# A change to a kernel

A Trainium2 kernel in raw Bass. Each change is traced through the code before it is run; then its result is given, and at the end why.

## The inputs

The reference program's inputs, by name, type and shape:

~~~text
L0_attn_x: float32 [4, 1024, 128]
L0_attn_Wqkv: float32 [128, 384]
L0_attn_Wo: float32 [128, 128]
L0_attn_conv_w: float32 [128, 7]
L0_ffn_gate_W: float32 [128, 8]
L0_ffn_W1: float32 [8, 128, 64]
L0_ffn_b1: float32 [8, 64]
L0_ffn_W2: float32 [8, 64, 128]
L0_ffn_b2: float32 [8, 128]
L0_ffn_Ws1: float32 [128, 64]
L0_ffn_bs1: float32 [64]
L0_ffn_Ws2: float32 [64, 128]
L0_ffn_bs2: float32 [128]
L0_ffn_route_scale: float32 []
~~~

## The kernel

This version passes the check below. Parts that the changes do not touch are left out, as marked.

~~~python
from contextlib import ExitStack
import numpy as np
import concourse.bass as bass
from concourse import mybir
F32 = mybir.dt.float32
BF16 = mybir.dt.bfloat16
ALU = mybir.AluOpType
ACT = mybir.ActivationFunctionType
AX_X = mybir.AxisListType.X
P = 128
HEADS = 8
HD = P // HEADS
# ... lines 13 to 15 left out
T = 1024
NT = T // P
HALF = 512
TPH = HALF // P
# ... lines 20 to 23 left out
LOW = -1
TERMS = [128, 512, 256, 0, 1, 2, 4, 8, 16, 32, 64, LOW]
NM = len(TERMS)
M_LOW = TERMS.index(LOW)
M_128 = TERMS.index(128)
M_TILES = TERMS.index(512)
M_SHIFT = TERMS.index(1)
SHIFTS = TERMS[M_SHIFT:M_LOW]
NV = M_LOW
SLOTS, QUADS = 3, 4
POOL_PRODUCTS = ((1, 0), (1, 1), (2, 0))
TERM_BUFS = 4
# ... lines 36 to 39 left out
PSA_V_TOK, PSA_FK_TOK, PSA_SCORES, PSA_SCORES_T, PSA_X, PSA_K, PSA_Q, PSA_V = range(8)
PSA_AHEAD = 2 * 4
N_PRODUCTS = (4, 6, 8)
N_SOFTMAX_STEPS = 5
N_CONV_STEPS = 2 * TAPS - 1
N_FRONT = 3
N_HIDDEN = 4
X3, C4, LOGITS = range(N_FRONT)
N_GATE_STEPS = 24
def upto(b, per_batch, n):
# ... lines 50 to 57 stand in the diff
    def __init__(self, sem, per_batch):
        self.sem, self.per_batch = sem, per_batch
    def start(self, eng, b):
        self.eng, self.b, self.n = eng, b, 0
    def __call__(self, ins):
        self.n += 1
        ins.then_inc(self.sem, 1)
        self.eng.wait_ge(self.sem, upto(self.b, self.per_batch, self.n))
    def done(self):
        assert self.n == self.per_batch, (self.n, self.per_batch)
def block_kernel(nc, x, Wqkv, Wo, conv_w, gate_W, W1, b1, W2, b2, Ws1, bs1, Ws2, bs2, route_scale, out):
    B = x.shape[0]
    x_tok = x.rearrange("b (j p) c -> b p j c", p=P)
    out_tok = out.rearrange("b (j p) c -> b p j c", p=P)
    with ExitStack() as ctx:
# ... lines 73 to 81 left out
        head_sel = sb("head_sel", [P, HEADS])
        head_mask = sb("head_mask", [P, P])
        slot_sel = sb("slot_sel", [P, SLOTS, 32])
        ksum_sel = sb("ksum_sel", [P, 32])
        mask = sb("mask", [P, NT, NM, HEADS])
# ... lines 87 to 115 left out
        logit = sb("logit", [P, NT, NM, HEADS])
        top = sb("top", [P, NT, HEADS])
        prob = sb("prob", [P, NT, NM, HEADS])
        den = sb("den", [P, NT, HEADS])
        rden = sb("rden", [P, NT, HEADS])
        zden = sb("zden", [P, NT, HEADS])
        wgt = sb("wgt", [P, NT, NM, HEADS])
# ... lines 123 to 128 left out
        qexp, fqT = sb("qexp", [P, T]), sb("fqT", [P, T])
        ksum = sb("ksum", [P, 1])
        kv = sb("kv", [P, P])
        prods = sb("prods", [P, 2 * QUADS, T])
# ... lines 133 to 137 left out
        low_terms = space[:, n_terms:n_terms + T].rearrange("p (j c) -> p j c", c=P)
# ... lines 139 to 151 left out
        psG = psum("psG", [P, 2, HALF])
        psH = psum("psH", [P, HALF])
        psY = psum("psY", [P, HALF])
        psF = psum("psF", [P, 2, HALF])
# ... lines 156 to 168 left out
        kv_summed, kv_ready = sem("kv_summed"), sem("kv_ready")
        prod_ready, group_summed = sem("prod_ready"), sem("group_summed")
        logit_ready, prob_ready, softmax_step = sem("logit_ready"), sem("prob_ready"), sem("softmax_step")
        v_shifted, low_ready, low_used = sem("v_shifted"), sem("low_ready"), sem("low_used")
        pool_prod_ready = sem("pool_prod_ready")
        terms_ready, terms_summed = sem("terms_ready"), sem("terms_summed")
        conv_step, hT_ready, y_ready, yc_ready = sem("conv_step"), sem("hT_ready"), sem("y_ready"), sem("yc_ready")
        ss2_ready, x2_ready, ss3_ready, xn3_ready = sem("ss2_ready"), sem("x2_ready"), sem("ss3_ready"), sem("xn3_ready")
        front_full, front_free = sem("front_full"), sem("front_free")
        hidden_full, hidden_free = sem("hidden_full"), sem("hidden_free")
        gates_turned = sem("gates_turned")
        gate_spread, gated = sem("gate_spread"), sem("gated")
        gate_step, gT_ready, experts_summed = sem("gate_step"), sem("gT_ready"), sem("experts_summed")
        ss4_ready, out_ready = sem("ss4_ready"), sem("out_ready")
        softmax_chain = Chain(softmax_step, N_SOFTMAX_STEPS)
        conv_chain = Chain(conv_step, N_CONV_STEPS)
        def bank(tile):
            return tile // TPH, bass.ts(tile % TPH, P)
        def product(eng, s, q):
            off = TERMS[SLOTS * q + s]
            t0 = HALF if off == 512 else 0
            return eng.tensor_tensor(prods[:, QUADS * (s % 2) + q, t0:T], qT[:, t0:T],
                                     kT[:, PRE - off + t0:PRE - off + T], ALU.mult)
        def x2_of(u):
# ... lines 193 to 205 stand in the diff
        def _(sp):
            sp.dma_start(x_in[:], x_tok[0]).then_inc(x_in_ld, 16)
            sp.dma_start(wqkv[:], Wqkv).then_inc(wqkv_ld, 16)
            sp.dma_start(cw[:], conv_w).then_inc(conv_ld, 16)
            sp.dma_start(wo[:], Wo).then_inc(wo_ld, 16)
            sp.dma_start(x_res[:], x_tok[0]).then_inc(x_res_ld, 16)
            sp.wait_ge(w_zeroed, 2)
            sp.dma_start(w1[:, 0:EXPERTS * HID].rearrange("d (e h) -> d e h", e=EXPERTS),
                         W1.rearrange("e d h -> d e h")).then_inc(ffn_ld, 16)
# ... lines 215 to 223 left out
            sp.dma_start(rscale[:], route_scale.rearrange("(a n) -> a n", a=1).to_broadcast([P, 1])).then_inc(ffn_ld, 16)
# ... lines 225 to 230 left out
            def shift_v(b):
                sp.wait_ge(psA_free, freed(b, PSA_V_TOK, 1))
                for n, off in enumerate(SHIFTS):
                    sp.dma_start(v_shift[off:P, n], v_tok[0:P - off]).then_inc(v_shifted, 16)
                    sp.dma_start(v_shift[0:off, n, 1:NT], v_tok[P - off:P, 0:NT - 1]).then_inc(v_shifted, 16)
            def store(u):
                sp.wait_ge(out_ready, upto(u, TPH, TPH))
                tiles = slice(u % 2 * TPH, (u % 2 + 1) * TPH)
                sp.dma_start(out_tok[u // 2][:, tiles], y_out[:, tiles]).then_inc(out_stored[u % 2], 16)
            for b in range(B + 1):
                if b < B - 1:
                    load_next(b)
                if b < B:
# ... lines 244 to 246 left out
                if 1 <= b < B:
# ... lines 248 to 250 left out
            store(2 * B - 1)
            for half in range(2):
                sp.wait_ge(out_stored[half], upto(B, N_DMA, 0))
        N_FFN_LD = 16 * 12
        @block.gpsimd
        def _(pool):
# ... lines 257 to 266 left out
            def constants():
                nc.gpsimd.affine_select(out=head_sel[:], in_=head_sel[:], compare_op=ALU.is_ge, fill=0.0, base=0,
                                        pattern=[[-HD, HEADS]], channel_multiplier=1)
                v = head_mask[:].rearrange("p (h d) -> p h d", h=HEADS)
                nc.gpsimd.affine_select(out=v, in_=v, compare_op=ALU.is_ge, fill=0.0, base=0,
                                        pattern=[[-HD, HEADS], [0, HD]], channel_multiplier=1).then_inc(pool_set, 1)
                pool.wait_ge(pool_set, 2)
                nc.gpsimd.affine_select(out=head_sel[:], in_=head_sel[:], compare_op=ALU.is_ge, fill=0.0, base=HD - 1,
                                        pattern=[[HD, HEADS]], channel_multiplier=-1)
                nc.gpsimd.affine_select(out=v, in_=v, compare_op=ALU.is_ge, fill=0.0, base=HD - 1,
                                        pattern=[[HD, HEADS], [0, HD]], channel_multiplier=-1).then_inc(pool_set, 1)
                pool.wait_ge(pool_set, 3)
                for s in range(SLOTS):
                    nc.gpsimd.tensor_copy(slot_sel[:, s, HEADS * s:HEADS * s + HEADS], head_sel[:])
                nc.gpsimd.memset(kT[:, 0:PRE], 0.0)
                nc.gpsimd.memset(vT[:, 0:VPRE], 0.0).then_inc(consts_ready, 1)
            def more_constants():
                for m, off in enumerate(TERMS):
                    v = mask[:, :, m, :]
                    if off == LOW:
                        nc.gpsimd.memset(v, -BIG)
                    else:
                        nc.gpsimd.affine_select(out=v, in_=v, compare_op=ALU.is_ge, fill=-BIG, base=-off,
                                                pattern=[[P, NT], [0, HEADS]], channel_multiplier=1)
                for n, off in enumerate(SHIFTS):
# ... lines 292 to 301 left out
            def rstd_of(var, src, scale, rstd, step, value, cols):
                nc.gpsimd.tensor_scalar(var[:, cols], src, scale, EPS, ALU.mult, ALU.add).then_inc(step, 1)
                pool.wait_ge(step, value)
                return nc.gpsimd.tensor_tensor(rstd[:, cols], var[:, cols], neg_half[:, cols], ALU.pow)
            def ln1(b):
# ... lines 307 to 309 left out
                nc.gpsimd.tensor_scalar(neg_mean[:, b % 3, :], mv[:, :, 0], -1.0, 0.0, ALU.mult, ALU.add)
                rstd_of(var1, mv[:, :, 1], 1.0, rstd1, ln1_step, upto(b, 2, 1), slice(0, NT)).then_inc(ln1_step, 1)
                pool.wait_ge(ln1_step, upto(b, 2, 2))
                nc.gpsimd.tensor_tensor(nmr1[:], neg_mean[:, b % 3, :], rstd1[:], ALU.mult).then_inc(ln1_ready, 1)
            def products(b, slots):
                for s in slots:
                    if s == 1:
                        pool.wait_ge(psA_free, freed(b - 1, PSA_Q, 1))
                        pool.wait_ge(y_ready, upto(b, 2, 0))
                    else:
                        pool.wait_ge(group_summed, upto(b, 2, 1))
                    for q in range(QUADS):
                        if (s, q) in POOL_PRODUCTS:
                            product(nc.gpsimd, s, q).then_inc(pool_prod_ready, 1)
            def conv_start(b):
# ... lines 325 to 327 left out
                else:
                    pool.wait_ge(hT_ready, upto(b, 2, 0))
                conv_chain.start(pool, b)
                conv_chain(nc.gpsimd.tensor_scalar(convT[:], vT[:, VPRE:VPRE + T], cw[:, TAPS - 1:TAPS], 0.0,
                                                   ALU.mult, ALU.add))
            def conv_taps(b, shifts):
                for shift in shifts:
                    conv_chain(nc.gpsimd.tensor_scalar(tapT[:], vT[:, VPRE - shift:VPRE - shift + T],
                                                       cw[:, TAPS - 1 - shift:TAPS - shift], 0.0,
                                                       ALU.mult, ALU.add))
                    conv_chain(nc.gpsimd.tensor_tensor(convT[:], convT[:], tapT[:], ALU.add))
            def ln2(u):
                pool.wait_ge(ss2_ready, u + 1)
                cols = slice(u % 2 * TPH, (u % 2 + 1) * TPH)
                rstd_of(var2, ss2[:, cols], 1.0 / P, rstd2, ln2_step, u + 1, cols).then_inc(ln2_ready, 1)
            def ln3(u):
                pool.wait_ge(ss3_ready, u + 1)
                cols = slice(u % 2 * TPH, (u % 2 + 1) * TPH)
                rstd_of(var3, ss3[:, cols], 1.0 / P, rstd3, ln3_step, upto(u, 2, 1), cols).then_inc(ln3_step, 1)
                pool.wait_ge(ln3_step, upto(u, 2, 2))
                nc.gpsimd.tensor_tensor(nmr3[:, cols], neg_mean[:, u // 2 % 3, cols], rstd3[:, cols],
                                        ALU.mult).then_inc(ln3_ready, 1)
            def ln4(u):
                pool.wait_ge(ss4_ready, u + 1)
                cols = slice(u % 2 * TPH, (u % 2 + 1) * TPH)
                rstd_of(var4, ss4[:, cols], 1.0 / P, rstd4, ln4_step, u + 1, cols).then_inc(ln4_ready, 1)
            ln1(0)
            constants()
            more_constants()
            products(0, (1,))
            for b in range(B + 1):
                attn, ffn, more = b < B, b >= 1, b < B - 1
# ... lines 360 to 369 stand in the diff
                    conv_start(b)
                    conv_taps(b, range(1, TAPS))
                    conv_chain.done()
                if ffn and attn:
                    ln4(u0)
                if attn:
                    ln2(2 * b)
                if more:
# ... lines 378 to 385 stand in the diff
                    ln4(u0)
                    ln4(u1)
        @block.scalar
        def _(act):
            def copy(dst, src):
                return nc.scalar.activation(dst, src, ACT.Copy)
            def evacuate(b, use, half, dst):
                act.wait_ge(psA_full, filled(b, use, half))
                copy(dst, psA[:, half, :]).then_inc(psA_free, 1)
# ... lines 395 to 401 left out
            def keep_normed(b):
                act.wait_ge(yc_ready, upto(b, 2, 0))
                copy(xn_res[:], xn[:]).then_inc(xn_kept, 1)
            def evacuate_x(b):
                for half in range(2):
                    evacuate(b - 1, PSA_X, half, xnT[:, bass.ts(half, HALF)])
# ... lines 408 to 410 left out
            def evacuate_q(b):
                for half in range(2):
                    evacuate(b - 1, PSA_Q, half, qT[:, bass.ts(half, HALF)])
# ... lines 414 to 417 left out
            def features(b):
# ... lines 419 to 422 left out
                act.wait_ge(low_used, b)
                nc.scalar.activation(fqT[:], qT[:], ACT.Relu).then_inc(q_feat, 1)
# ... lines 425 to 431 left out
            def scores(b):
                for half in range(2):
                    evacuate(b, PSA_SCORES, half, scoresT[:, bass.ts(half, HALF)])
            def exponentials(b):
                act.wait_ge(logit_ready, upto(b, 1, 1))
                nc.scalar.activation(prob[:], logit[:], ACT.Exp, scale=float(HD) ** -0.5).then_inc(prob_ready, 1)
            def unit_tiles(u):
                return range(u % 2 * TPH, (u % 2 + 1) * TPH)
            def half_cols(u):
                return bass.ts(u % 2, HALF)
            def norm2(u):
                act.wait_ge(yc_ready, u + 1)
# ... lines 444 to 446 left out
            def norm3_squares(u):
                for n, j in enumerate(unit_tiles(u)):
# ... lines 449 to 458 left out
            def evacuate_x3(u):
                act.wait_ge(front_full, upto(u, N_FRONT, 1))
                copy(x3T[:, half_cols(u)], front(u, X3)).then_inc(front_free, 1)
            def gate_logits(u):
                act.wait_ge(front_full, upto(u, N_FRONT, 2))
                copy(gate_shared[:, half_cols(u)], front(u, C4)).then_inc(front_free, 1)
                act.wait_ge(front_full, upto(u, N_FRONT, 3))
# ... lines 466 to 469 left out
            def hidden(u, chunks):
                if u == 0:
                    act.wait_ge(ffn_ld, N_FFN_LD)
                for c in chunks:
                    act.wait_ge(hidden_full, upto(u, N_HIDDEN, c + 1))
                    nc.scalar.activation(hid[:, c, half_cols(u)], hidden_bank(u, c), ACT.Gelu,
                                         bias=b1c[:, c:c + 1]).then_inc(hidden_free, 1)
# ... lines 477 to 479 left out
            def gates_expert_major(u):
                act.wait_ge(gates_turned, u + 1)
                parts = psG[0:24, 1, :].bitcast(BF16)[:, 0:HALF]
                copy(gT[:], parts).then_inc(gT_ready, 1)
                copy(hid[0:24, 4, half_cols(u)], parts).then_inc(gT_ready, 1)
            def norm4(u):
                act.wait_ge(experts_summed, u + 1)
                y = outputs(u)
                for n, j in enumerate(unit_tiles(u)):
                    last = nc.scalar.activation(squares4[:, j, :], y[:, bass.ts(n, P)], ACT.Square, accum_out=ss4[:, j:j + 1])
# ... lines 490 to 496 left out
            for b in range(B + 1):
                attn, ffn, more = b < B, b >= 1, b < B - 1
                u0, u1 = 2 * b - 2, 2 * b - 1
                if attn:
# ... lines 501 to 504 left out
                    if ffn:
                        evacuate_x3(u0)
                    if ffn:
                        gate_logits(u0)
                    keep_normed(b)
                    if ffn:
# ... lines 511 to 513 left out
                    if ffn:
# ... lines 515 to 517 left out
                        gates_expert_major(u0)
# ... lines 519 to 522 left out
                    if ffn:
                        gate_logits(u1)
                    if more and b:
                        normalise1(b + 1)
                    if ffn:
                        hidden(u1, range(0, 2))
                        norm4(u0)
                    if more:
                        evacuate_x(b + 1)
                    if ffn:
                        hidden(u1, range(2, 4))
                        shared_hidden(u1)
                    if more:
# ... lines 536 to 539 left out
                    if ffn:
                        gates_expert_major(u1)
                    norm2(2 * b)
                    if not more:
# ... lines 544 to 546 left out
                    if more:
                        evacuate_v(b + 1)
                    if more and b:
                        features(b + 1)
                    if more:
# ... lines 552 to 556 left out
                        if ffn:
                            norm4(u1)
                else:
# ... lines 560 to 569 left out
                    gates_expert_major(u0)
                    hidden(u1, range(4))
                    shared_hidden(u1)
                    gates_expert_major(u1)
# ... lines 574 to 576 left out
        def _(dve):
# ... lines 578 to 591 left out
            def centre_weights():
# ... lines 593 to 599 left out
                nc.vector.tensor_scalar(row_mean[:], row_mean[:], 1.0 / P, None, ALU.mult).then_inc(w_means, 1)
                dve.wait_ge(w_means, 2)
                nc.vector.tensor_scalar(wo[:], wo[:], row_mean[:, 0:1], None, ALU.subtract)
                nc.vector.tensor_tensor(w2[:], w2[:], row_mean[:, 1:1 + CH].unsqueeze(2).to_broadcast([P, CH, P]),
                                        ALU.subtract).then_inc(w_centred, 1)
            def key_features(b):
                dve.wait_ge(k_feat, upto(b, 1, 1))
                nc.vector.scalar_tensor_tensor(out=fkT[:], in0=kexp[:], scalar=1.0, in1=fkT[:], op0=ALU.min,
                                               op1=ALU.add, accum_out=ksum[:]).then_inc(fk_ready, 1)
            def query_features(b):
# ... lines 610 to 628 stand in the diff
                pz = psA[:].rearrange("p a (j r) -> p (a j) r", r=P)
                z0 = 32 * (M_LOW // SLOTS) + HEADS * (M_LOW % SLOTS)
                nc.vector.tensor_scalar(zden[:], pz[:, :, z0:z0 + HEADS], 1e-6, None, ALU.add)
                for half in range(2):
                    ins = nc.vector.tensor_tensor(
                        logit[:, half * TPH:(half + 1) * TPH].rearrange("p j (q s) h -> p (j q) (s h)", s=SLOTS),
                        psA[:, half, :].rearrange("p (r c) -> p r c", c=32)[:, :, 0:SLOTS * HEADS],
                        mask[:, half * TPH:(half + 1) * TPH].rearrange("p j (q s) h -> p (j q) (s h)", s=SLOTS),
                        ALU.add)
                    ins.then_inc(scores_read, 1)
                dve.wait_ge(scores_read, upto(b, 2, 2))
                softmax_chain(nc.vector.tensor_reduce(top[:], logit[:].rearrange("p j m h -> p j h m"), AX_X, ALU.max))
                nc.vector.tensor_tensor(logit[:], logit[:], top[:].unsqueeze(2).to_broadcast([P, NT, NM, HEADS]),
                                        ALU.subtract).then_inc(logit_ready, 1)
            def softmax_weights(b):
                dve.wait_ge(prob_ready, upto(b, 1, 1))
                softmax_chain(nc.vector.tensor_reduce(den[:], prob[:].rearrange("p j m h -> p j h m"), AX_X, ALU.add))
                softmax_chain(nc.vector.reciprocal(rden[:], den[:]))
                softmax_chain(nc.vector.tensor_tensor(wgt[:], prob[:],
                                                      rden[:].unsqueeze(2).to_broadcast([P, NT, NM, HEADS]),
                                                      ALU.mult))
# ... lines 650 to 659 stand in the diff
                    dve.wait_ge(v_shifted, upto(b, N_SHIFT_DMA, N_SHIFT_DMA))
                if j >= TERM_BUFS:
                    dve.wait_ge(terms_summed, upto(b, NT, j - TERM_BUFS + 1))
                n = 1 + min(j // 2, 2)
                def term(m0, m1, src):
                    w = wgt[:, j, m0:m1, :].unsqueeze(3).to_broadcast([P, m1 - m0, HEADS, HD])
                    dst = terms[:, j % TERM_BUFS, m0:m1, :].rearrange("p m (h d) -> p m h d", d=HD)
                    return nc.vector.tensor_tensor(dst, src.rearrange("p m (h d) -> p m h d", d=HD), w, ALU.mult)
                if n > 1:
                    term(M_TILES + 3 - n, M_TILES + 3, v_tok[:, j - 2 * (n - 1):j + 1:2, :])
                else:
                    term(M_TILES + 2, M_TILES + 3, v_tok[:, j:j + 1, :])
                beside(0)
                if j >= 1:
                    term(M_128, M_128 + 1, v_tok[:, j - 1:j, :])
                beside(1)
                term(M_SHIFT, M_LOW, v_shift[:, :, j, :]).then_inc(terms_ready, 1)
                beside(2)
            def add_conv(b, half):
                dve.wait_ge(terms_summed, upto(b, NT, TPH * (half + 1)))
                dve.wait_ge(conv_step, upto(b, N_CONV_STEPS, N_CONV_STEPS))
                cols = bass.ts(half, HALF)
                nc.vector.tensor_tensor(hT[:, cols], psH[:], convT[:, cols], ALU.add).then_inc(hT_ready, 1)
            def add_normed(b, half):
                dve.wait_ge(y_ready, upto(b, 2, half + 1))
                dve.wait_ge(xn_kept, upto(b, 1, 1))
# ... lines 686 to 692 stand in the diff
                if 0 < b < B - 1:
                    dve.wait_ge(out_ready, upto(u - 1, TPH, 0))
# ... lines 695 to 700 stand in the diff
                m1, c1, m2, c2, msum, mrec = (t[:] for t in gmax)
                tt, ts, red = nc.vector.tensor_tensor, nc.vector.tensor_scalar, nc.vector.tensor_reduce
                rec, copy = nc.vector.reciprocal, nc.vector.tensor_copy
                def spread(t):
                    return t.unsqueeze(2).to_broadcast(bc)
                for n in steps:
                    if n == 0:
                        dve.wait_ge(front_free, upto(u, N_FRONT, 3))
                    if n or u:
                        dve.wait_ge(gate_step, upto(u, N_GATE_STEPS, n))
                    if n == 0:
                        ins = ts(den_, gexp[:], 1.0, None, ALU.add)
                    elif n == 1:
                        ins = rec(sig, den_)
                    elif n == 2:
                        ins = ts(score, sig, rscale[:], None, ALU.mult)
                    elif n == 3:
                        ins = red(m1, score, AX_X, ALU.max)
                    elif n == 4:
                        ins = tt(eq, score, spread(m1), ALU.is_equal)
                    elif n == 5:
                        ins = tt(cand, eq, first_pref[:], ALU.mult)
                    elif n == 6:
                        ins = red(c1, cand, AX_X, ALU.max)
                    elif n == 7:
                        ins = tt(one1, cand, spread(c1), ALU.is_equal)
                    elif n == 8:
                        ins = nc.vector.scalar_tensor_tensor(out=rest, in0=one1, scalar=-BIG, in1=score,
                                                             op0=ALU.mult, op1=ALU.add)
                    elif n == 9:
                        ins = red(m2, rest, AX_X, ALU.max)
                    elif n == 10:
                        ins = tt(eq, rest, spread(m2), ALU.is_equal)
                    elif n == 11:
                        ins = tt(cand, eq, first_pref[:], ALU.mult)
                    elif n == 12:
                        ins = red(c2, cand, AX_X, ALU.max)
                    elif n == 13:
                        ins = tt(one2, cand, spread(c2), ALU.is_equal)
                    elif n == 14:
                        ins = tt(both, one1, one2, ALU.add)
                    elif n == 15:
                        ins = tt(both, both, score, ALU.mult)
                    elif n == 16:
                        ins = tt(msum, m1, m2, ALU.add)
                    elif n == 17:
                        ins = rec(mrec, msum)
                    elif n == 18:
                        ins = tt(g, both, spread(mrec), ALU.mult)
                    elif n == 19:
# ... lines 751 to 753 left out
                    elif n == 20:
                        ins = tt(rest, g, gparts[:, :, 0, :], ALU.subtract)
                    elif n == 21:
                        ins = copy(gparts[:, :, 1, :], rest)
                    elif n == 22:
                        ins = tt(cand, rest, gparts[:, :, 1, :], ALU.subtract)
                    else:
                        ins = copy(gparts[:, :, 2, :], cand)
                    ins.then_inc(gate_step, 1)
            def gate_hidden(u, chunks):
                cols = bass.ts(u % 2, HALF)
                for c in chunks:
                    dve.wait_ge(gate_spread, upto(u, 4, c + 1))
                    nc.vector.tensor_tensor(hid[:, c, cols], hid[:, c, cols], psG[:, c % 2, :],
                                            ALU.mult).then_inc(gated, 1)
            def finish(u):
                if u >= 2:
                    dve.wait_ge(out_stored[u % 2], upto(u // 2, N_DMA, 0))
                dve.wait_ge(ln4_ready, u + 1)
                for n in range(TPH):
                    j = u % 2 * TPH + n
                    y = outputs(u)[:, bass.ts(n, P)]
                    nc.vector.scalar_tensor_tensor(out=y_out[:, j, :], in0=y, scalar=rstd4[:, j:j + 1],
                                                   in1=x2_of(u)[:, j, :], op0=ALU.mult, op1=ALU.add).then_inc(out_ready, 1)
            stats(0)
            dve.wait_ge(consts_ready, 1)
            dve.wait_ge(zeros_set, 1)
            for b in range(B + 1):
                attn, ffn, more = b < B, b >= 1, b < B - 1
                u0, u1 = 2 * b - 2, 2 * b - 1
                if attn:
                    products(b, 0)
                    if b == 0:
                        key_features(0)
                    query_features(b)
                    if more:
                        stats(b + 1)
                if b == 0:
# ... lines 792 to 808 stand in the diff
                    softmax_weights(b)
                    weigh_low(b)
                    for j in range(NT):
                        def two_gate_steps(n):
                            if ffn and j < TPH:
                                gates(u1, range(2 * (3 * j + n), 2 * (3 * j + n + 1)))
                        weigh(b, j, two_gate_steps)
                        if ffn:
                            if j == 3:
                                finish(u0)
# ... lines 819 to 824 left out
                    residual(2 * b)
                    add_conv(b, 1)
                    if more:
                        key_features(b + 1)
                    add_normed(b, 1)
                else:
                    gates(u0, range(0, 24))
                    gates(u1, range(0, 24))
                    gate_hidden(u0, range(0, 4))
                    finish(u0 - 1)
                    gate_hidden(u1, range(0, 4))
                    finish(u0)
                    finish(u1)
        @block.tensor
        def _(pe):
            def claim_psA(b, use, half):
                if use == PSA_X:
                    if b >= 0:
                        pe.wait_ge(scores_read, upto(b, 2, half + 1))
                elif use == PSA_V_TOK:
                    pe.wait_ge(psA_free, freed(b - 1, PSA_V, half))
                else:
                    pe.wait_ge(psA_free, freed(b, use - 1, half))
            def turn(b, use, src, later_half=None):
                for j in range(NT):
                    h, cols = bank(j)
                    if j == TPH and later_half:
                        pe.wait_ge(*later_half)
                    if j % TPH == 0:
                        claim_psA(b, use, h)
                    ins = pe.transpose(psA[:, h, cols], src(j), ident[:])
                    if j % TPH == TPH - 1:
                        ins.then_inc(psA_full, 1)
            def project(b, use, part):
                for half in range(2):
                    claim_psA(b, use, half)
                    pe.matmul(psA[:, half, :], wqkv[:, bass.ts(part, P)], xnT[:, bass.ts(half, HALF)],
# ... lines 862 to 873 left out
            def token_major_fk(b):
                pe.wait_ge(fk_ready, upto(b, 1, 1))
                turn(b, PSA_FK_TOK, lambda j: fkT[:, bass.ts(j, P)])
            def linear_state(b, first):
                if not first:
                    pe.wait_ge(yc_ready, upto(b, 2, 0))
                pe.wait_ge(psA_free, freed(b, PSA_FK_TOK, 1))
                for j in range(NT):
                    ins = pe.matmul(psY[:, 0:P], fk_tok[:, j, :], v_tok[:, j, :], start=(j == 0), stop=(j == NT - 1))
                ins.then_inc(kv_summed, 1)
            def sum_heads(b, s):
                pe.wait_ge(prod_ready, upto(b, N_PRODUCTS[2], N_PRODUCTS[s]))
                if s:
                    pe.wait_ge(pool_prod_ready, upto(b, len(POOL_PRODUCTS), s + 1))
                if s == 2:
                    pe.wait_ge(fq_ready, upto(b, 1, 1))
                    pe.wait_ge(kv_ready, upto(b, 1, 1))
                for half in range(2):
                    if s == 0:
                        claim_psA(b, PSA_SCORES, half)
                    cols = bass.ts(half, HALF)
                    for q in range(QUADS):
                        off = TERMS[SLOTS * q + s]
                        none = off == 512 and half == 0
                        if none:
                            continue
                        low = off == LOW
                        ins = pe.matmul(psA[32 * q:32 * q + 32, half, :], ksum_sel[:] if low else slot_sel[:, s, :],
                                        fqT[:, cols] if low else prods[:, QUADS * (s % 2) + q, cols],
                                        start=(s == 0), stop=(s == 2))
                    if s == 2:
                        ins.then_inc(psA_full, 1)
                if s < 2:
                    ins.then_inc(group_summed, 1)
# ... lines 908 to 923 stand in the diff
                for m in live:
                    ins = pe.matmul(dst, terms[:, j % TERM_BUFS, m, :], ident[:], is_transpose=True,
                                    start=False, stop=(m == live[-1]))
                ins.then_inc(terms_summed, 1)
            def output(b, half):
                pe.wait_ge(hT_ready, upto(b, 2, half + 1))
                if half:
                    pe.wait_ge(yc_ready, upto(b, 2, 1))
                elif b:
                    pe.wait_ge(out_ready, upto(2 * b - 1, TPH, 0))
                for j in range(TPH * half, TPH * (half + 1)):
                    ins = pe.matmul(psY[:, bass.ts(j % TPH, P)], hT[:, bass.ts(j, P)], wo[:], start=True, stop=True)
                ins.then_inc(y_ready, 1)
            def unit_tiles(u):
                return range(u % 2 * TPH, (u % 2 + 1) * TPH)
            def half_cols(u):
                return bass.ts(u % 2, HALF)
            def turn_x3(u):
                if u == 2 * B - 2:
                    pe.wait_ge(hT_ready, 2 * B)
# ... lines 944 to 950 stand in the diff
                ins.then_inc(front_full, 1)
# ... lines 952 to 961 stand in the diff
                pe.wait_ge(front_free, upto(u, N_FRONT, 2))
                for n, j in enumerate(unit_tiles(u)):
                    ins = pe.transpose(front(u, LOGITS)[:, bass.ts(n, EXPERTS)], gate_shared[0:EXPERTS, bass.ts(j, P)],
                                       ident[0:EXPERTS, 0:EXPERTS])
                ins.then_inc(front_full, 1)
            def hidden(u, chunks):
                for c in chunks:
                    if c >= 2 or u >= 2 * B - 2:
                        pe.wait_ge(hidden_free, upto(u, N_HIDDEN, c - 1))
                    else:
# ... lines 972 to 979 stand in the diff
                dst = psG[0:24, 1, :].bitcast(BF16)
                for n in range(TPH):
                    ins = pe.transpose(dst[:, bass.ts(n, P)], gparts[:, n].rearrange("p a e -> p (a e)"), identb[:])
# ... lines 983 to 988 stand in the diff
                        pe.wait_ge(gated, upto(u, 4, c - 1))
                    pe.matmul(psG[:, c % 2, :], gate_sel[:, c, :], gT[:], start=True, stop=True).then_inc(gate_spread, 1)
            def experts_out(u):
                if u >= 2 * B - 3:
# ... lines 993 to 1003 stand in the diff
                pe.wait_ge(gated, upto(u, 4, 4))
                for n, j in enumerate(unit_tiles(u)):
                    for c in range(CH):
                        ins = pe.matmul(dst[:, bass.ts(n, P)], hid[:, c, bass.ts(j, P)], w2[:, c, :],
                                        start=(c == 0), stop=(c == CH - 1))
                ins.then_inc(experts_summed, 1)
            pe.wait_ge(ident_ready, 1)
            pe.wait_ge(wqkv_ld, 16)
            turn_x(0)
            project_k(0)
            project_q(0)
            project_v(0)
            for b in range(B + 1):
                attn, ffn, more = b < B, b >= 1, b < B - 1
                u0, u1 = 2 * b - 2, 2 * b - 1
                if attn:
# ... lines 1020 to 1031 stand in the diff
                        turn_logits(u0)
                    sum_heads(b, 1)
                    if ffn:
                        hidden(u0, range(0, 2))
                    sum_heads(b, 2)
# ... lines 1037 to 1051 stand in the diff
                        project_k(b + 1)
                        project_q(b + 1)
                    if ffn:
                        experts_out(u0)
                    for j in range(NT):
                        if ffn:
# ... lines 1058 to 1064 stand in the diff
                            if j == 1 and b:
                                turn_x(b + 1)
                            if j == 3 and b:
                                project_k(b + 1)
                            if j == 4 and b:
                                project_q(b + 1)
                            if j == 6:
                                project_v(b + 1)
                        sum_terms(b, j)
                        if j == TPH:
                            output(b, 0)
                    output(b, 1)
                    if more:
                        token_major_v(b + 1)
                        token_major_fk(b + 1)
                    if ffn:
                        experts_out(u1)
                else:
                    turn_x3(u0)
                    gate_logits(u0)
                    turn_logits(u0)
                    hidden(u0, range(0, 2))
# ... lines 1087 to 1099 stand in the diff
_INS = ['L0_attn_x', 'L0_attn_Wqkv', 'L0_attn_Wo', 'L0_attn_conv_w', 'L0_ffn_gate_W', 'L0_ffn_W1', 'L0_ffn_b1',
        'L0_ffn_W2', 'L0_ffn_b2', 'L0_ffn_Ws1', 'L0_ffn_bs1', 'L0_ffn_Ws2', 'L0_ffn_bs2', 'L0_ffn_route_scale']
def kernel(**inputs):
    import concourse.bacc as bacc
    from concourse.bass_utils import run_bass_kernel_spmd
    nc = bacc.Bacc("TRN2", target_bir_lowering=False, num_devices=1)
    arrays, args = {}, []
    for name in _INS:
        a = np.ascontiguousarray(inputs[name])
        if a.ndim == 0:
# ... lines 1110 to 1117 left out
~~~

## The check

Each version is built for the chip and then run in the instruction-level simulator with its race detector on. The run must end, and the outputs must be finite and agree with the reference within bounds. A version can fail by a data race, a semaphore race, a deadlock, NaN or inf, wrong values, a read of memory that it has not written, or a refusal by the build. The simulator fills memory that was never written with NaN and refuses most reads of bytes that still belong to an earlier tile.

## Change 1, to the kernel above

~~~diff
--- before.py
+++ after.py
@@ -50,8 +50,8 @@
     return b * per_batch + n
 def filled(b, use, half):
     return upto(b, N_PSA_FULL, PSA_AHEAD + 2 * use + half + 1)
-def psF_fill(u, use):
-    return upto(u // 2, 2 * (N_FRONT + N_HIDDEN) + 1, (N_FRONT + N_HIDDEN) * (u % 2) + use)
+def psF_bank(u, use):
+    return upto(u, N_FRONT + N_HIDDEN, use) % 2
 def freed(b, use, half):
     return upto(b, N_PSA_FREE, PSA_AHEAD + 2 * (use - (use > PSA_SCORES_T)) + half + 1)
 class Chain:
@@ -193,13 +193,13 @@
             return x2[:] if u < 2 * B - 2 else qexp[:].rearrange("p (j c) -> p j c", c=P)
         def front(u, use):
             if u < 2 * B - 2:
-                return psF[:, psF_fill(u, use) % 2, :]
+                return psF[:, psF_bank(u, use), :]
             return psY[:] if use == C4 else psH[:]
         def hidden_bank(u, c):
-            return psF[:, psF_fill(u, N_FRONT + c) % 2, :]
+            return psF[:, psF_bank(u, N_FRONT + c), :]
         def outputs(u):
             if u < 2 * B - 3:
-                return psF[:, psF_fill(u, N_FRONT + N_HIDDEN) % 2, :] if u % 2 else psY[:]
+                return psG[:, 0, :] if u % 2 else psY[:]
             return psA[:, u % 2, :]
         block = ctx.enter_context(nc.Block())
         @block.sync
@@ -360,10 +360,12 @@
                 u0, u1 = 2 * b - 2, 2 * b - 1
                 if ffn:
                     ln2(u1)
+                if attn:
+                    products(b, (2,))
+                if 2 <= b < B:
+                    ln4(u0 - 1)
                 if more:
                     ln1(b + 1)
-                if attn:
-                    products(b, (2,))
                 if ffn and attn:
                     ln3(u1)
                 if attn:
@@ -378,8 +380,6 @@
                     products(b + 1, (1,))
                 if attn:
                     ln3(2 * b)
-                if ffn and more:
-                    ln4(u1)
                 if not attn:
                     ln3(u1)
                     ln4(u0 - 1)
@@ -610,19 +610,22 @@
                 dve.wait_ge(q_feat, upto(b, 1, 1))
                 nc.vector.scalar_tensor_tensor(out=fqT[:], in0=qexp[:], scalar=1.0, in1=fqT[:], op0=ALU.min,
                                                op1=ALU.add).then_inc(fq_ready, 1)
-            def products(b, s):
+            def products(b, s, beside=lambda n: None):
                 if s == 0:
                     dve.wait_ge(psA_free, freed(b - 1, PSA_Q, 1))
                 if s == 2:
                     dve.wait_ge(group_summed, upto(b, 2, 1))
-                for q in range(QUADS):
-                    if TERMS[SLOTS * q + s] != LOW and (s, q) not in POOL_PRODUCTS:
-                        product(nc.vector, s, q).then_inc(prod_ready, 1)
-            def linear_state(b):
+                mine = [q for q in range(QUADS) if TERMS[SLOTS * q + s] != LOW and (s, q) not in POOL_PRODUCTS]
+                for n, q in enumerate(mine):
+                    product(nc.vector, s, q).then_inc(prod_ready, 1)
+                    beside(n)
+            def linear_state(b, beside):
                 dve.wait_ge(fk_ready, upto(b, 1, 1))
                 nc.vector.tensor_scalar(ksum_sel[:, 16:16 + HEADS], head_sel[:], ksum[:], None, ALU.mult)
+                beside(0)
                 dve.wait_ge(kv_summed, upto(b, 1, 1))
                 nc.vector.tensor_tensor(kv[:], psY[:, 0:P], head_mask[:], ALU.mult).then_inc(kv_ready, 1)
+                beside(1)
             def softmax_logits(b):
                 dve.wait_ge(psA_full, filled(b, PSA_SCORES_T, 1))
                 softmax_chain.start(dve, b)
@@ -650,10 +653,12 @@
                 softmax_chain(nc.vector.reciprocal(wgt[:, :, M_LOW, :], zden[:]))
             def weigh_low(b):
                 dve.wait_ge(low_ready, upto(b, 1, 1))
-                w = wgt[:, :, M_LOW, :].unsqueeze(3).to_broadcast([P, NT, HEADS, HD])
-                ins = nc.vector.tensor_tensor(low_terms.rearrange("p j (h d) -> p j h d", d=HD),
-                                              psG[:].rearrange("p a (j h d) -> p (a j) h d", h=HEADS, d=HD),
-                                              w, ALU.mult)
+                for half, src in enumerate((psH, psY)):
+                    tiles = slice(half * TPH, (half + 1) * TPH)
+                    w = wgt[:, tiles, M_LOW, :].unsqueeze(3).to_broadcast([P, TPH, HEADS, HD])
+                    ins = nc.vector.tensor_tensor(low_terms[:, tiles].rearrange("p j (h d) -> p j h d", d=HD),
+                                                  src[:].rearrange("p (j h d) -> p j h d", h=HEADS, d=HD),
+                                                  w, ALU.mult)
                 ins.then_inc(low_used, 1)
             def weigh(b, j, beside):
                 if j == 0:
@@ -686,7 +691,7 @@
                 tiles = slice(half * TPH, (half + 1) * TPH)
                 nc.vector.tensor_tensor(yc[:, tiles, :], psY[:].rearrange("p (j c) -> p j c", c=P),
                                         xn_res[:, tiles, :], ALU.add).then_inc(yc_ready, 1)
-            def residual(u):
+            def residual(u, beside=lambda n: None):
                 b, half = u // 2, u % 2
                 dve.wait_ge(x_res_ld, upto(b, N_DMA, 16))
                 dve.wait_ge(ln2_ready, u + 1)
@@ -695,6 +700,7 @@
                 for j in range(half * TPH, (half + 1) * TPH):
                     nc.vector.scalar_tensor_tensor(out=x2_of(u)[:, j, :], in0=yc[:, j, :], scalar=rstd2[:, j:j + 1],
                                                    in1=x_res[:, j, :], op0=ALU.mult, op1=ALU.add).then_inc(x2_ready, 1)
+                    beside(j % TPH)
             def gates(u, steps):
                 bc = [P, TPH, EXPERTS]
                 den_, sig, score, eq, cand, one1, rest, one2, both, g = (t[:] for t in gtmp)
@@ -792,17 +798,22 @@
                     centre_weights()
                 if attn:
                     products(b, 1)
-                    if b >= 2:
-                        finish(u0 - 1)
+                def gate_step_of(u, first):
+                    def beside(n):
+                        if attn and ffn:
+                            gates(u, (first + n,))
+                    return beside
+                if attn and b >= 2:
+                    finish(u0 - 1)
                 if ffn:
-                    residual(u1)
+                    residual(u1, gate_step_of(u0, 0))
                 if attn:
-                    products(b, 2)
-                    linear_state(b)
+                    products(b, 2, gate_step_of(u0, 4))
+                    linear_state(b, gate_step_of(u0, 6))
                     if b == 0:
                         dve.wait_ge(consts_ready, 2)
                     if ffn:
-                        gates(u0, range(0, 24))
+                        gates(u0, range(8, 24))
                     softmax_logits(b)
                     if ffn:
                         gate_hidden(u0, range(0, 4))
@@ -908,16 +919,19 @@
             def turn_scores(b):
                 turn(b, PSA_SCORES_T, lambda j: scoresT[:, bass.ts(j, P)])
             def low(b):
+                pe.wait_ge(kv_ready, b + 1)
                 if b:
-                    pe.wait_ge(gated, upto(b, 8, -4))
+                    pe.wait_ge(hT_ready, 2 * b)
                 for j in range(NT):
-                    h, cols = bank(j)
-                    ins = pe.matmul(psG[:, h, cols], fqT[:, bass.ts(j, P)], kv[:], start=True, stop=True)
+                    dst = (psY if j // TPH else psH)[:, bass.ts(j % TPH, P)]
+                    ins = pe.matmul(dst, fqT[:, bass.ts(j, P)], kv[:], start=True, stop=True)
                 ins.then_inc(low_ready, 1)
             def sum_terms(b, j):
                 pe.wait_ge(terms_ready, upto(b, NT, j + 1))
-                if j % TPH == 0 and (b or j):
-                    pe.wait_ge(hT_ready, upto(b, 2, j // TPH))
+                if j == 0:
+                    pe.wait_ge(low_used, b + 1)
+                elif j == TPH:
+                    pe.wait_ge(hT_ready, upto(b, 2, 1))
                 dst = psH[:, bass.ts(j % TPH, P)]
                 pe.matmul(dst, low_terms[:, j, :], ident[:], is_transpose=True, start=True, stop=False)
                 live = [m for m in range(NV) if TERMS[m] < P or TERMS[m] // P <= j]
@@ -944,7 +958,7 @@
                 elif u == 2 * B - 1:
                     pe.wait_ge(front_free, upto(u, N_FRONT, 0))
                 elif u:
-                    pe.wait_ge(hidden_free, upto(u, N_HIDDEN, -(u % 2)))
+                    pe.wait_ge(hidden_free, upto(u, N_HIDDEN, -1))
                 pe.wait_ge(xn3_ready, u + 1)
                 for n, j in enumerate(unit_tiles(u)):
                     ins = pe.transpose(front(u, X3)[:, bass.ts(n, P)], xn3[:, j, :], ident[:])
@@ -952,10 +966,8 @@
             def gate_logits(u):
                 if u == 2 * B - 2:
                     pe.wait_ge(yc_ready, 2 * B)
-                elif u < 2 * B - 2 and u % 2:
+                elif u < 2 * B - 2 and u:
                     pe.wait_ge(hidden_free, upto(u, N_HIDDEN, 0))
-                elif u < 2 * B - 2 and u:
-                    pe.wait_ge(out_ready, upto(u, TPH, 0))
                 pe.wait_ge(front_free, upto(u, N_FRONT, 1))
                 pe.matmul(front(u, C4), w1[:, 4 * P:5 * P], x3T[:, half_cols(u)], start=True, stop=True).then_inc(front_full, 1)
             def turn_logits(u):
@@ -972,8 +984,7 @@
                         pe.wait_ge(front_free, upto(u, N_FRONT, c + 2))
                     pe.matmul(hidden_bank(u, c), w1[:, bass.ts(c, P)], x3T[:, half_cols(u)],
                               start=True, stop=True).then_inc(hidden_full, 1)
-            def gates_expert_major(u, low_of):
-                pe.wait_ge(low_used, low_of + 1)
+            def gates_expert_major(u):
                 if u:
                     pe.wait_ge(gated, upto(u, 4, 0))
                 pe.wait_ge(gate_step, upto(u, N_GATE_STEPS, N_GATE_STEPS))
@@ -983,6 +994,8 @@
                 ins.then_inc(gates_turned, 1)
             def spread_gates(u, chunks):
                 for c in chunks:
+                    if c == 0 and u % 2 == 0 and 0 < u < 2 * B - 2:
+                        pe.wait_ge(out_ready, upto(u, TPH, 0))
                     if c < 2:
                         pe.wait_ge(gT_ready, upto(u, 2, c + 1))
                     else:
@@ -993,11 +1006,8 @@
                     pe.wait_ge(scores_read, 2 * B)
                     if u == 2 * B - 1:
                         pe.wait_ge(out_ready, upto(u - 1, TPH, 0))
-                elif u % 2:
-                    pe.wait_ge(hidden_free, upto(u, N_HIDDEN, 3))
-                else:
-                    pe.wait_ge(kv_ready, u // 2 + 2)
-                    pe.wait_ge(yc_ready, u + 2)
+                elif u % 2 == 0:
+                    pe.wait_ge(low_used, u // 2 + 2)
                 dst = outputs(u)
                 pe.wait_ge(hidden_free, upto(u, N_HIDDEN, 4))
                 pe.wait_ge(gT_ready, upto(u, 2, 2))
@@ -1020,12 +1030,10 @@
                     if b == 0:
                         token_major_v(b)
                         token_major_fk(b)
-                    if ffn:
-                        turn_x3(u0)
-                    if b == 0:
                         pe.wait_ge(consts_ready, 1)
                     sum_heads(b, 0)
                     if ffn:
+                        turn_x3(u0)
                         gate_logits(u0)
                     linear_state(b, b == 0)
                     if ffn:
@@ -1037,15 +1045,15 @@
                     if ffn:
                         hidden(u0, range(2, 4))
                     turn_scores(b)
-                    if ffn:
-                        gates_expert_major(u0, b - 1)
+                    low(b)
+                    if ffn:
                         turn_x3(u1)
+                        gates_expert_major(u0)
                         spread_gates(u0, range(2))
                         gate_logits(u1)
                         spread_gates(u0, range(2, 4))
                         turn_logits(u1)
                         hidden(u1, range(0, 2))
-                    low(b)
                     if b == 0:
                         pe.wait_ge(w_centred, 1)
                         turn_x(b + 1)
@@ -1058,7 +1066,7 @@
                             if j == 2:
                                 hidden(u1, range(2, 4))
                             if j == 4:
-                                gates_expert_major(u1, b)
+                                gates_expert_major(u1)
                             if j in (5, 6):
                                 spread_gates(u1, range(2 * (j - 5), 2 * (j - 4)))
                         if more:
@@ -1087,13 +1095,13 @@
                     turn_x3(u1)
                     gate_logits(u1)
                     turn_logits(u1)
-                    gates_expert_major(u0, b - 1)
+                    gates_expert_major(u0)
                     hidden(u0, range(2, 4))
                     spread_gates(u0, range(0, 2))
                     hidden(u1, range(0, 2))
                     spread_gates(u0, range(2, 4))
                     hidden(u1, range(2, 4))
-                    gates_expert_major(u1, b - 1)
+                    gates_expert_major(u1)
                     spread_gates(u1, range(0, 4))
                     experts_out(u0)
                     experts_out(u1)
~~~

### Trace

1. Hunks in diff order.
 - Helpers: `psF_bank` replaces `psF_fill`; `outputs` of odd u moves from psF to `psG[:, 0, :]`.
 - Pool: `products(b, (2,))` goes before `ln1(b + 1)`; `ln4` of odd units moves from the end of a trip to the next trip.
 - DVE: `products`, `linear_state` and `residual` take gate steps beside them; `weigh_low` reads psH and psY; `finish(u0 - 1)` is hoisted out of an `if`.
 - PE: `low` writes psH/psY, with new waits there and in `sum_terms`, `turn_x3`, `gate_logits`, `spread_gates` and `experts_out`; `gates_expert_major` loses its `low_used` wait; `turn_x3(u0)`, `low(b)` and `turn_x3(u1)` move.

2. psF banks: is each fill held until the second fill before it has been read? The bank is (7u+use)%2. The PE order is X3, C4, LOGITS, hidden 0..3, unit after unit.
 - X3 of u follows hidden c=2 of u-1 in its bank, which needs `hidden_free` 4u-1. The new line waits for exactly that.
 - C4 follows hidden c=3, so 4u, and that is waited for. LOGITS needs front_free 3u+1 and waits for 3u+2.
 - Hidden 0 and 1 wait `c + 2`, so 3u+2 and 3u+3, covering C4 and LOGITS. Hidden 2 and 3 wait `c - 1`, covering hidden 0 and 1.

3. The boundary u=2B-2 differs, because front uses psH/psY there. Hidden c=0 takes bank (7u+3)%2 = 1. For u-1, c=3 has fill 7u-1, also bank 1. The wait is only `upto(u, 4, -1)` = 4u-1, while c=3 frees at 4u. Is that a PSUM race? `experts_out(2B-3)` stands earlier on PE and waits `hidden_free, upto(u, N_HIDDEN, 4)` = 4(2B-3)+4 = 4(2B-2). PE has therefore already passed 4u, and the suspicion falls. c=1 takes bank 0, last used by c=2, also covered.

4. psG bank 0 now holds odd outputs. `experts_out(u1)` waits `gated, upto(u, 4, 4)`, so the DVE reads of both psG banks are over. The next writer of bank 0 is `spread_gates(u0)` c=0 in the next trip. With B large, u=2 waits out_ready 8, which is `finish(1)` complete; `finish` follows `ln4`, which follows Act's `norm4`. The last such u is 2B-4, waiting 4(2B-4), which is `finish(2B-5)`. For u=2B-2 the preceding odd output is in psA, so no wait is needed. `gates_expert_major` writes bank 1, a different bank from the output, and waits `gated` 4u. Losing `low_used` there is harmless because `low` no longer touches psG.

5. psH. `low(b)` waits hT_ready 2b, so `add_conv(b-1, 1)` has read the bank. `sum_terms(b, 0)` waits low_used b+1, after `weigh_low` has read both banks; j=4 waits hT_ready 2b+1. At b=0, `low(0)` is the first user. For u=2B-2, `turn_x3` waits hT_ready 2B. All covered.

6. psY. `linear_state(b)` writes columns 0:P after yc_ready 2b. `low(b)` waits kv_ready b+1, after the DVE read into `kv`. `experts_out(u0)` waits low_used u0//2+2 = b+1: for u=0, b=1, that is 2. `output(b, 0)` waits out_ready 4(2b-1), meaning `finish(2b-2)`. At b=0, `sum_terms(0, 0)` has already waited low_used 1. Each matmul of `low` is `start=True, stop=True` on its own columns, so the cleared bits of the bank, as the Trainium skill's PSUM page gives them, damage nothing.

7. `weigh_low` shapes: `low_terms[:, tiles]` is [P,4,128], viewed [P,4,8,16]; psH and psY are 512 columns as [P,4,8,16]; w is the same. There is one PSUM input, the other being SBUF. `low_used` is incremented once, on the last of two DVE instructions. Old `low_terms` reads ended before hT_ready 2b, through terms_summed.

8. Gate steps: `residual` gives n=0..3, so steps 0..3. For s=2 the terms are 256, 2, 16, LOW; q=0 is Pool's, `mine`=[1,2], so steps 4, 5. `linear_state` gives 6, 7, then `range(8, 24)`. All 24 are present in order. At b=B the callback does nothing and `range(0, 24)` runs. At b=0, ffn is false.

9. Can step 0 inside `residual(u1)` deadlock? It waits front_free 3u0+3. PE reaches `turn_logits(u0)` after `sum_heads(b, 0)` (prod_ready from the earlier `products(b, 0)`), `turn_x3(u0)`, `gate_logits(u0)`, and `linear_state(b)` (yc_ready 2b, issued last trip). None needs a later DVE instruction. Act's `evacuate_x3(u0)` and `gate_logits(u0)` stand near the top of its trip, before `keep_normed`. Lines 501 to 504 are left out; squares of u1 there would need `x2_ready` of all tiles. Nothing printed puts them there.

10. PE now does `turn_x3(u1)` before `gates_expert_major(u0)`. It needs xn3 of u1 from Act. Act's `gates_expert_major(u0)` waits `gates_turned`. A cycle exists only if Act normalises u1 after that call; lines 515 to 517 and 519 to 522 are left out, so the printed text does not settle it. Pool's `ln3(u1)` needs only squares of u1, whose x2 comes from `residual(u1)`, ahead of the softmax. No printed cycle.

11. Pool: `products(b, (2,))` waits group_summed 2b+1, from `sum_heads(b, 0)`, which needs no Pool work later than it except constants already set. `ln4(u0 - 1)` runs for b=2..B-1, units 1..2B-5, and b=B keeps 2B-3: each odd unit once, in order with the even ones. `finish(u0 - 1)` waits for it; Pool reaches it after `ln2(u1)` and the product, neither needing DVE past that point. `pool_prod_ready` order stays (1,0), (1,1), (2,0).

12. Buffers: `residual(u1)` overwrites x2 tiles last read by `finish(u1-2)` = `finish(u0-1)`, still ahead of it and covered by out_ready. In the trips with `attn`, `gexp` of u0 is read at step 0 long before PE, past gate_step 24, issues `turn_logits(u1)`. `kv` and `ksum_sel` rewrites follow last trip's `low` and `sum_heads`. `fqT` is rewritten after low_used b.

13. Forecast: no fault is established in the printed lines. The riskiest new access is the odd output in `psG[:, 0, :]`, closed by `pe.wait_ge(out_ready, upto(u, TPH, 0))` in `spread_gates`; the psF boundary is closed by `experts_out`. The remaining risk is a deadlock through Act's omitted order. A pass is expected.

Verdict before the run: it passes the check (chance of passing: 77 in 100).

### Result

The version passed the check.

## Why change 1 passed

A near version deadlocked:

~~~text
DeadlockException: Deadlock detected!
simulate(): machine quiescent with 21 timeline(s) still parked — deadlock:
  core 0 I-126: parked on SemWait { wait: SyncWait { sync_type: semaphore, id: 166, ant_name: Some("out_ready"), wait_mode: sem_ge_imm, wait_value: Some(8), wait_reg: None }, receive_overhead_ns: 0 }
  core 0 I-1462: parked on SemWait { wait: SyncWait { sync_type: semaphore, id: 166, ant_name: Some("out_ready"), wait_mode: sem_ge_imm, wait_value: Some(8), wait_reg: None }, receive_overhead_ns: 7 }
[cut]
~~~

From that version to this one:

~~~diff
--- before.py
+++ after.py
@@ -773,5 +773,5 @@
                     nc.vector.tensor_tensor(hid[:, c, cols], hid[:, c, cols], psG[:, c % 2, :],
                                             ALU.mult).then_inc(gated, 1)
-            def finish(u, beside=lambda n: None):
+            def finish(u):
                 if u >= 2:
                     dve.wait_ge(out_stored[u % 2], upto(u // 2, N_DMA, 0))
@@ -782,5 +782,4 @@
                     nc.vector.scalar_tensor_tensor(out=y_out[:, j, :], in0=y, scalar=rstd4[:, j:j + 1],
                                                    in1=x2_of(u)[:, j, :], op0=ALU.mult, op1=ALU.add).then_inc(out_ready, 1)
-                    beside(n)
             stats(0)
             dve.wait_ge(consts_ready, 1)
@@ -805,4 +804,6 @@
                             gates(u, (first + n,))
                     return beside
+                if attn and b >= 2:
+                    finish(u0 - 1)
                 if ffn:
                     residual(u1, gate_step_of(u0, 0))
@@ -810,10 +811,8 @@
                     products(b, 2, gate_step_of(u0, 4))
                     linear_state(b, gate_step_of(u0, 6))
-                    if b >= 2:
-                        finish(u0 - 1, gate_step_of(u0, 8))
                     if b == 0:
                         dve.wait_ge(consts_ready, 2)
                     if ffn:
-                        gates(u0, range(12 if b >= 2 else 8, 24))
+                        gates(u0, range(8, 24))
                     softmax_logits(b)
                     if ffn:
~~~

The place that could most easily have broken is the DVE order of `finish(u0 - 1)` and `residual(u1, gate_step_of(u0, 0))`. The residual contains `if 0 < b < B - 1:` and `dve.wait_ge(out_ready, upto(u - 1, TPH, 0))`, where its own `b` is `u // 2`. In outer trip 2, u1 = 3, so it waits for 4·2 = 8. `finish(0)` and `finish(1)` supply four increments each, and `finish(1)` is `finish(u0 - 1)` on the same queue. The passing version issues it first, under `if attn and b >= 2:`, as the original kernel did.

The near version called `finish(u0 - 1, gate_step_of(u0, 8))` after `linear_state`, behind that wait. `out_ready` stopped at 4, and the message shows two instructions parked on `out_ready` at 8. One is likely the residual's wait and the other likely `store(1)` on the sync queue, which also waits for 8; the message names no engine.

The last trip calls `finish(u0 - 1)` after `residual(u1)`, but there the residual's `b` is B - 1, so the wait is skipped. `residual(2 * b)` waits for 4(2b - 1), supplied by `finish(u0)` at `j == 3`. The deciding rule comes from the code: a queue cannot pass a wait whose increments stand behind it on that queue.

On a chip. No chip run of this version is shown, and a pass in the simulator leaves that open.

The trace in hindsight. The forecast was right. Step 12 came nearest: it has `finish(u0 - 1)` "still ahead of it and covered by out_ready", which is the order that matters, but it used it only for the overwrite of x2. The self-wait on DVE was not tested as a deadlock. Step 9 tested only the `front_free` wait of gate step 0 inside the residual, and step 13 ranked `psG[:, 0, :]` as riskiest. Steps 9 and 10 rested on left-out Act lines; the pass settles their doubt of a cycle there for the simulated run. The recounted bank and semaphore numbers of steps 2 to 6 hold.

To carry over. When calls that wait on and increment the same semaphore are reordered on one in-order queue, compute the wait's value for the first trip where it is active and check that every increment it needs from that queue is issued earlier.
